# Layer-0 query split, release of its PSUM bank, and the end-of-trip order of the maxima, row transposes, norm chain and context work across the engines

A Trainium2 kernel in raw Bass, reviewed for correctness before it was run.

## The reference

~~~python
import numpy as np
import jax
import jax.numpy as jnp
def _softmax(x, axis=-1):
    return jax.nn.softmax(x, axis=axis)
def _gelu(x):
    return jax.nn.gelu(x, approximate=True)
def _silu(x):
    return jax.nn.silu(x)
def _sigmoid(x):
    return jax.nn.sigmoid(x)
def _layernorm(x, axis=-1, eps=1e-05):
    m = jnp.mean(x, axis=axis, keepdims=True)
    v = jnp.var(x, axis=axis, keepdims=True)
    return (x - m) / jnp.sqrt(v + eps)
def _scatter_add(tgt, idx, src, axis=0):
    return tgt.at[idx].add(src)
def _segment_sum(src, seg, n):
    return jax.ops.segment_sum(src, seg, n)
kernel_name = 'mk_cond_resid_d2_seqx_r4_38e995'
def setup_inputs(seed: int=0):
    np.random.seed(seed)
    _w = jnp.asarray
    def _rec_inputs():
        import jax
        import jax.numpy as jnp
        _rk = jax.random.key(seed)
        x = 7.22e-05 + 1 * jax.random.normal(jax.random.fold_in(_rk, 1), (16, 256, 512), jnp.float32)
        _lenS = 256 - jax.random.randint(jax.random.fold_in(_rk, 7), (16,), 0, max(1, 256 // 4) + 1, jnp.int32)
        _lenS2 = 256 - jax.random.randint(jax.random.fold_in(_rk, 8), (16,), 0, max(1, 256 // 4) + 1, jnp.int32)
        cond_2048 = jax.random.bernoulli(jax.random.fold_in(_rk, 11), 0.5063, (16, 512)).astype(jnp.float32)
        return (x, cond_2048)
    x, cond_2048 = _rec_inputs()
    def _L0_cond_setup():
        import jax, jax.numpy as jnp
        import numpy as np
        NH = 8
        NEG = -1e+30
        key = jax.random.key(seed)
        k1, k2, k3, k4 = jax.random.split(key, 4)
        B, D, T = (4, 256, 512)
        x = jax.random.normal(k1, (B, D, T), dtype=jnp.float32)
        mask = jax.random.randint(k2, (B, T), 0, 2).astype(jnp.float32)
        lim = float(np.sqrt(6.0 / (D + D)))
        Wq = jax.random.uniform(k3, (D, D), dtype=jnp.float32, minval=-lim, maxval=lim)
        Wo = jax.random.uniform(k4, (D, D), dtype=jnp.float32, minval=-lim, maxval=lim)
        return {'x': x, 'mask': mask, 'Wq': Wq, 'Wo': Wo}
    _L0_cond_all = _L0_cond_setup()
    _L0_cond_in = {k: v for k, v in _L0_cond_all.items() if k in ('Wq', 'Wo')}
    del _L0_cond_all
    def _L1_cond_setup():
        import jax, jax.numpy as jnp
        import numpy as np
        HEADS = 16
        EPS = 1e-06
        def _rms_norm(x, g):
            xf = x.astype(jnp.float32)
            y = xf * jax.lax.rsqrt(jnp.mean(xf * xf, axis=-1, keepdims=True) + EPS)
            return y.astype(x.dtype) * g
        key = jax.random.key(seed)
        ks = jax.random.split(key, 6)
        b, n, dim, emb_dim = (4, 512, 512, 512)
        d_head = dim // HEADS
        return {'x': jax.random.normal(ks[0], (b, n, dim), jnp.float32), 'emb': jax.random.normal(ks[1], (b, 1, emb_dim), jnp.float32), 'W_emb': jax.random.normal(ks[2], (emb_dim, 2 * dim), jnp.float32) * emb_dim ** (-0.5), 'b_emb': jnp.zeros((2 * dim,), jnp.float32), 'g_norm': jnp.ones((dim,), jnp.float32), 'W_qkv': jax.random.normal(ks[3], (dim, 3 * dim), jnp.float32) * dim ** (-0.5), 'g_q': jnp.ones((d_head,), jnp.float32), 'g_k': jnp.ones((d_head,), jnp.float32), 'W_out': jax.random.normal(ks[4], (dim, dim), jnp.float32) * dim ** (-0.5)}
    _L1_cond_all = _L1_cond_setup()
    _L1_cond_in = {k: v for k, v in _L1_cond_all.items() if k in ('W_emb', 'b_emb', 'g_norm', 'W_qkv', 'g_q', 'g_k', 'W_out')}
    del _L1_cond_all
    return {'x': x, 'cond_2048': cond_2048, 'L0_cond_Wq': _L0_cond_in['Wq'], 'L0_cond_Wo': _L0_cond_in['Wo'], 'L1_cond_W_emb': _L1_cond_in['W_emb'], 'L1_cond_b_emb': _L1_cond_in['b_emb'], 'L1_cond_g_norm': _L1_cond_in['g_norm'], 'L1_cond_W_qkv': _L1_cond_in['W_qkv'], 'L1_cond_g_q': _L1_cond_in['g_q'], 'L1_cond_g_k': _L1_cond_in['g_k'], 'L1_cond_W_out': _L1_cond_in['W_out']}
def reference(x, cond_2048, L0_cond_Wq, L0_cond_Wo, L1_cond_W_emb, L1_cond_b_emb, L1_cond_g_norm, L1_cond_W_qkv, L1_cond_g_q, L1_cond_g_k, L1_cond_W_out):
    import jax
    import jax.numpy as jnp
    def _L0_cond_ref(x, mask, Wq, Wo):
        import jax, jax.numpy as jnp
        import numpy as np
        NH = 8
        NEG = -1e+30
        B, D, T = x.shape
        dk = D // NH
        scale = 1.0 / jnp.sqrt(jnp.asarray(dk, x.dtype))
        xt = jnp.transpose(x, (0, 2, 1))
        q = xt @ Wq.T
        qh = q.reshape(B, T, NH, dk).transpose(0, 2, 1, 3)
        scores = scale * jnp.einsum('bhqd,bhkd->bhqk', qh, qh)
        cmask = mask[:, None, None, :]
        rmask = mask[:, None, :, None]
        logits = (scores * cmask + (1.0 - cmask) * NEG) * rmask
        attn = jax.nn.softmax(logits, axis=-1)
        ctx = jnp.einsum('bhqk,bhkd->bhqd', attn, qh)
        ctx = ctx.transpose(0, 2, 1, 3).reshape(B, T, D)
        out = ctx @ Wo.T
        return jnp.transpose(out, (0, 2, 1))
    def _L1_cond_ref(x, emb, W_emb, b_emb, g_norm, W_qkv, g_q, g_k, W_out):
        import jax, jax.numpy as jnp
        import numpy as np
        HEADS = 16
        EPS = 1e-06
        def _rms_norm(x, g):
            xf = x.astype(jnp.float32)
            y = xf * jax.lax.rsqrt(jnp.mean(xf * xf, axis=-1, keepdims=True) + EPS)
            return y.astype(x.dtype) * g
        b, n, dim = x.shape
        h = HEADS
        d = dim // h
        scale_shift = emb @ W_emb + b_emb
        scale, shift = jnp.split(scale_shift, 2, axis=-1)
        xn = _rms_norm(x, g_norm) * (1.0 + scale) + shift
        qkv = xn @ W_qkv
        qkv = qkv.reshape(b, n, 3, h, d)
        q, k, v = jnp.moveaxis(qkv, 2, 0)
        q = jnp.swapaxes(q, 1, 2)
        k = jnp.swapaxes(k, 1, 2)
        v = jnp.swapaxes(v, 1, 2)
        q = _rms_norm(q, g_q)
        k = _rms_norm(k, g_k)
        logits = jnp.einsum('bhqd,bhkd->bhqk', q, k) * d ** (-0.5)
        attn = jax.nn.softmax(logits, axis=-1)
        o = jnp.einsum('bhqk,bhkd->bhqd', attn, v)
        o = jnp.swapaxes(o, 1, 2).reshape(b, n, dim)
        return o + o @ W_out
    x = x + _L0_cond_ref(x, cond_2048, L0_cond_Wq, L0_cond_Wo)
    x = x + _L1_cond_ref(x, cond_2048[:, None, :], L1_cond_W_emb, L1_cond_b_emb, L1_cond_g_norm, L1_cond_W_qkv, L1_cond_g_q, L1_cond_g_k, L1_cond_W_out)
    return x
_drawn_inputs = setup_inputs
def setup_inputs(seed=0):
    import zlib
    import numpy as np
    out = dict(_drawn_inputs(seed))
    spreads = {'L1_cond_b_emb': (0.0, 0.1),
     'L1_cond_g_norm': (1.0, 0.2),
     'L1_cond_g_q': (1.0, 0.592),
     'L1_cond_g_k': (1.0, 0.6)}
    factors = {}
    for name, (base, spread) in spreads.items():
        noise = np.random.default_rng([zlib.crc32(name.encode()), seed]).standard_normal(out[name].shape)
        drawn = base * np.exp(spread * noise) if base else spread * noise
        out[name] = jnp.asarray(drawn.astype(out[name].dtype))
    for name, factor in factors.items():
        out[name] = (out[name] * factor).astype(out[name].dtype)
    return out
~~~

## The kernel before

This version passed the check below.

Parts that the change does not touch are left out, as marked.

~~~python
from contextlib import ExitStack
import numpy as np
import concourse.bass as bass
from concourse import mybir
F32 = mybir.dt.float32
F32R = mybir.dt.float32r
ALU = mybir.AluOpType
ACT = mybir.ActivationFunctionType
AX = mybir.AxisListType
NB = 16
P = 128
D0, T0 = 256, 512
N1, DM = 256, 512
DH = 32
H0, H1 = D0 // DH, DM // DH
QH = 4
Q0, Q1 = H0 // QH, H1 // QH
KB0, KB1 = T0 // P, N1 // P
SCALE = float(DH) ** -0.5
SCALE_RAW = SCALE * DH
EPS = 1e-6
NEG = 1e30
MAX_IN = {"A": (6, 6, 4, 0), "B": (0, 5, 6, 5), "C": (6, 3, 4, 3)}
LOOP = (3, NB - 1)
def units(seg, g, k):
    first, n = sum(MAX_IN[seg][:g]), MAX_IN[seg][g]
    return range(first + -(-k * n // QH), first + -(-(k + 1) * n // QH))
class Event:
    def __init__(self, sem, per):
        self.sem, self.per = sem, per
    def at(self, b, n=None):
        n = self.per if n is None else n
        if not isinstance(b, int):
            return b * self.per + n
        return max(0, min(b * self.per + n, NB * self.per))
class Turns:
# ... lines 37 to 41 left out
    def _count(self, key, i, mine):
        def upto(i):
            n = 0
            for j in range(-1, i + 1):
                for k, (_, off) in enumerate(self.uses):
                    if (j < i or k <= self.place[key]) and 0 <= j + off < NB and mine(k):
                        n += 1
            return n
# ... lines 50 to 53 left out
    def nth(self, key, i):
        return self._count(key, i, lambda k: True)
    def nth_of_slot(self, key, i):
        return self._count(key, i, lambda k: k % self.n == self.slot(key))
def before(count, n):
    return max(0, count - n) if isinstance(count, int) else count - n
def cond_resid(nc, x, cond, cond_t, wq_t, wo_t, w_emb, b_emb_t, g_norm_t, w_qkv, g_q_t, g_k_t, w_out, out):
# ... lines 61 to 63 left out
    with ctx:
        def sb(name, shape, dt=F32):
            return ctx.enter_context(nc.sbuf_tensor(name, shape, dt))
        def pb(name, shape):
            return ctx.enter_context(nc.psum_tensor(name, shape, F32))
        def ev(name, per):
            return Event(ctx.enter_context(nc.semaphore(name)), per)
        WQ = sb("WQ", [P, 2, D0])
        WO = sb("WO", [P, 2, D0])
        WQKV = sb("WQKV", [P, 4, 3 * DM])
        WOUT = sb("WOUT", [P, 4, DM])
        CT = sb("CT", [P, 4, NB])
        KBIAS = sb("KBIAS", [P, 4, NB])
        KCOL = sb("KCOL", [P, 4])
        BEMB = sb("BEMB", [P, 8])
        GN = sb("GN", [P, 4])
        GQK = sb("GQK", [P, 2])
        AMOD = sb("AMOD", [P, 4, NB])
        SMOD = sb("SMOD", [P, 4, NB])
        IDENT = sb("IDENT", [P, P])
        ONES = sb("ONES", [P, DH])
        A0 = sb("A0", [P, H0, T0], F32R)
        B0 = sb("B0", [P, H0, T0], F32R)
        XIN = sb("XIN", [P, 2, T0])
        CBM = sb("CBM", [P, T0])
        CBR = sb("CBR", [P, T0])
        XMC = sb("XMC", [P, 2, T0])
        XS = sb("XS", [P, 2])
        MEAN = sb("MEAN", [P, 2, NB])
        QHI = sb("QHI", [P, 2, T0], F32R)
        QLO = sb("QLO", [P, 2, T0], F32R)
        QF = sb("QF", [P, 2, T0])
        OUTT = sb("OUTT", [P, 2, DM])
# ... lines 97 to 103 left out
        SS = sb("SS", [P, 2])
        RSTD = sb("RSTD", [P, 2])
        YSQ = sb("YSQ", [P, 2, DM])
        XNT = sb("XNT", [P, 4, N1])
        QK = sb("QK", [P, 2, 2 * DM])
        SSQ = sb("SSQ", [P, 2, 2 * H1])
        RQK = sb("RQK", [P, 2, 2 * H1])
        HALF = sb("HALF", [P, 2 * H1])
        KQHI = sb("KQHI", [P, 2, Q1, N1], F32R)
        KQLO = sb("KQLO", [P, 2, Q1, N1], F32R)
# ... lines 114 to 117 left out
        OT = sb("OT", [P, Q1, N1])
        E = sb("E", [P, 2, QH, T0])
        WEMB = E[:, :, :, :].rearrange("p a h t -> p (a h t)").rearrange("p (c n) -> p c n", c=4)
        R0 = QK[:, 0, 0:T0]
        TT = QK[:, 0, T0:2 * T0]
        CINV = QK[:, 1, 0:T0]
        PM = [pb(f"PM{k}", [P, 512]) for k in range(2)]
        PS = [pb(f"PS{k}", [P, 512]) for k in range(2)]
        PO = pb("PO", [P, 512])
        PD = pb("PD", [P, 512])
        PX = [pb(f"PX{k}", [P, 512]) for k in range(2)]
# ... lines 129 to 131 left out
        consts_set = ev("consts_set", 0)
        ident_set = ev("ident_set", 0)
        mod_full = ev("mod_full", 0)
        mod_done = ev("mod_done", 0)
        xin_in = ev("xin_in", 16)
        cbm_in = ev("cbm_in", 16)
        cbr_in = ev("cbr_in", 16)
        xres_in = ev("xres_in", 16)
        xm_done = ev("xm_done", 2)
        xs_done = ev("xs_done", 1)
        p0_full = ev("p0_full", 3)
        qhi_done = ev("qhi_done", 2)
        qf_done = ev("qf_done", 2)
        stack0_in = [[ev(f"stack0_in{q}{h}", 6 * 16) for h in range(QH)] for q in range(Q0)]
        t0_full = ev("t0_full", 2)
        m0_full = ev("m0_full", 32)
        n0_full = ev("n0_full", 2)
        row0_in = [ev(f"row0_in{q}", 16) for q in range(Q0)]
        s0_full = ev("s0_full", 32)
        kcol_done = ev("kcol_done", 1)
        cinv_done = ev("cinv_done", 1)
        recip0_done = ev("recip0_done", 4)
        rc_done = ev("rc_done", 2)
        tt_done = ev("tt_done", 2)
        m_done = ev("m_done", 2)
# ... lines 157 to 181 left out
        max_done = ctx.enter_context(nc.semaphore("max_done"))
        exp_done = ctx.enter_context(nc.semaphore("exp_done"))
        pv_done = ctx.enter_context(nc.semaphore("pv_done"))
        sum_done = ctx.enter_context(nc.semaphore("sum_done"))
        context_taken = ctx.enter_context(nc.semaphore("context_taken"))
        sums_taken = ctx.enter_context(nc.semaphore("sums_taken"))
        other_taken = [ctx.enter_context(nc.semaphore(f"other_taken{k}")) for k in range(2)]
# ... lines 189 to 199 left out
        def has(i, off):
            return not isinstance(i, int) or 0 <= i + off < NB
        def held(eng, count):
            return count if isinstance(count, int) else eng.to_reg(count)
        def taken(key):
# ... lines 205 to 216 left out
        def _(pe):
# ... lines 218 to 228 left out
            def project0(i, b, mt):
                if mt == 0:
                    pe.wait_ge(xm_done.sem, xm_done.at(b))
                pe.wait_ge(taken(("p0", mt)), before(other.nth_of_slot(("p0", mt), i), 1))
                bank = PX[other.slot(("p0", mt))]
                for c in range(2):
                    last = mm(bank[:, :], WQ[:, c, mt * P:(mt + 1) * P], XMC[:, c, :], start=(c == 0), stop=(c == 1))
                last.then_inc(p0_full.sem, 1)
            def project_mean(i, b):
                pe.wait_ge(taken(("mean", 0)), before(other.nth_of_slot(("mean", 0), i), 1))
                pe.wait_ge(xs_done.sem, xs_done.at(b))
                bank = PX[other.slot(("mean", 0))]
                for mt in range(2):
                    for c in range(2):
                        last = mm(bank[:, mt:mt + 1], WQ[:, c, mt * P:(mt + 1) * P], XS[:, c:c + 1],
                                  start=(c == 0), stop=(c == 1))
                last.then_inc(p0_full.sem, 1)
            def values0(i, b, mt):
                pe.wait_ge(taken(("t0", mt)), before(other.nth_of_slot(("t0", mt), i), 1))
                pe.wait_ge(qf_done.sem, qf_done.at(b, mt + 1))
                bank = PX[other.slot(("t0", mt))]
                for kb in range(KB0):
                    last = tp(bank[:, kb * P:(kb + 1) * P], QF[:, mt, kb * P:(kb + 1) * P], IDENT[:, :])
                last.then_inc(t0_full.sem, 1)
            def max0(seg, i, b, q, u):
                hq, kb = u // KB0, u % KB0
                h = q * QH + hq
                if kb == 0:
                    pe.wait_ge(stack0_in[q][hq].sem, stack0_in[q][hq].at(b))
                pe.wait_ge(max_done, before(maxima.nth((seg, u), i), 2))
                mm(PM[maxima.slot((seg, u))][:, :], A0[0:96, h, kb * P:(kb + 1) * P], B0[0:96, h, :],
                   start=True, stop=True).then_inc(m0_full.sem, 1)
            def max1(i, b, u):
# ... lines 262 to 264 left out
                pe.wait_ge(max_done, before(maxima.nth(("B", u), i), 2))
                bank = PM[maxima.slot(("B", u))]
                for qb in range(2):
                    last = mm(bank[:, qb * N1:(qb + 1) * N1], KQHI[own, 0, c, qb * P:(qb + 1) * P], KQHI[own, 1, c, :],
                              start=True, stop=True)
                last.then_inc(m1_full.sem, 1)
            def rows0(i, b, q):
                pe.wait_ge(taken(("n0", q)), before(other.nth_of_slot(("n0", q), i), 1))
                pe.wait_ge(max_done, maxima.nth(("AC"[q == 0], 15), i))
                tp(PX[other.slot(("n0", q))][0:16, 0:P], NM0[:, q, :], IDENT[:, :]).then_inc(n0_full.sem, 1)
            def rows1(i, b):
                pe.wait_ge(taken(("n1", 0)), before(other.nth_of_slot(("n1", 0), i), 1))
                pe.wait_ge(max_done, maxima.nth(("B", 15), i))
                tp(PX[other.slot(("n1", 0))][0:2 * H1, 0:P], NM1[:, :], IDENT[:, :]).then_inc(n1_full.sem, 1)
            def score0(seg, i, b, q, g, hq):
                u, h = g * QH + hq, q * QH + hq
# ... lines 281 to 299 left out
            def values_weighted0(seg, i, q, g):
                if g == 0:
                    pe.wait_ge(context_taken, before(context.nth(seg, i), 1))
                    pe.wait_ge(taken(("t0", q)), other.nth_of_slot(("t0", q), i - 1))
                pe.wait_ge(exp_done, scores.nth((seg, QH * g + QH - 1), i))
                for h in range(QH):
# ... lines 306 to 315 left out
            def values_weighted1(i, c):
                pe.wait_ge(context_taken, before(context.nth(("C", c), i), 1))
                if c == 0:
                    pe.wait_ge(taken(("v1", 0)), other.nth_of_slot(("v1", 0), i))
                    pe.wait_ge(taken(("v1", 1)), other.nth_of_slot(("v1", 1), i))
                pe.wait_ge(exp_done, scores.nth(("C", QH * c + QH - 1), i))
                for kb in range(KB1):
# ... lines 323 to 335 left out
            def out0(i, b, mt):
                pe.wait_ge(ctx_done.sem, ctx_done.at(b))
                pe.wait_ge(taken(("w0", mt)), before(other.nth_of_slot(("w0", mt), i), 1))
                bank = PX[other.slot(("w0", mt))]
                for c in range(2):
                    last = mm(bank[:, :], WO[:, c, mt * P:(mt + 1) * P], XMC[:, c, :], start=(c == 0), stop=(c == 1))
                last.then_inc(w0_full.sem, 1)
            def norm_rows(i, b):
                pe.wait_ge(y_done.sem, y_done.at(b))
                for k in range(2):
                    pe.wait_ge(taken(("t1", k)), before(other.nth_of_slot(("t1", k), i), 1))
                    bank = PX[other.slot(("t1", k))]
                    for cc in range(2):
# ... lines 349 to 353 left out
            def project1(i, b, key, t, part, event):
                pe.wait_ge(taken(key), before(other.nth_of_slot(key, i), 1))
                if key == ("p1", 0):
                    pe.wait_ge(taken(("t1", 1)), other.nth_of_slot(("t1", 1), i - 1))
                bank = PX[other.slot(key)]
                for c in range(4):
# ... lines 360 to 362 left out
            def heads_rows(i, b, part):
                pe.wait_ge(qn_done.sem, qn_done.at(b))
                for k in range(2):
                    key = ("tq", 2 * part + k)
                    pe.wait_ge(taken(key), before(other.nth_of_slot(key, i), 1))
                    bank = PX[other.slot(key)]
                    for cc in range(2):
# ... lines 370 to 374 left out
            def out1(i, b, t):
                pe.wait_ge(ot_done.sem, ot_done.at(b))
                pe.wait_ge(taken(("w1", t)), before(other.nth_of_slot(("w1", t), i), 1))
                bank = PX[other.slot(("w1", t))]
                for c in range(4):
                    last = mm(bank[:, :], OT[:, c, t * P:(t + 1) * P], WOUT[:, c, :], start=(c == 0), stop=(c == 3))
                last.then_inc(w1_full.sem, 1)
            def iteration(i):
# ... lines 383 to 387 left out
                def step_b(g, k):
                    if has(i, 0):
                        score0("B", i, i, 1, g, k)
                    if has(i, -1):
                        for u in units("B", g, k):
                            max1(i, i - 1, u)
                def step_c(g, k):
                    if has(i, -1):
                        score1(i, i - 1, g, k)
# ... lines 397 to 477 left out
                if has(i, -2):
                    out1(i, i - 2, 1)
                step_c(0, 0)
                step_c(0, 1)
                if has(i, 0):
                    values_weighted0("B", i, 1, 3)
                step_c(0, 2)
                if has(i, -1):
                    project1(i, i - 1, ("v1", 1), 1, 2, v1_full)
                step_c(0, 3)
                if has(i, 0):
                    weights_summed0("B", i, 3)
                step_c(1, 0)
                if has(i, 1):
                    values0(i, i + 1, 1)
                for g in range(1, 4):
                    if g > 1:
                        step_c(g, 0)
                    step_c(g, 1)
                    if has(i, -1):
                        values_weighted1(i, g - 1)
                    step_c(g, 2)
                    step_c(g, 3)
                    if g == 3 and has(i, 1):
                        rows0(i, i + 1, 0)
                    if has(i, -1):
                        weights_summed1(i, g - 1)
                    if g == 2 and has(i, 0):
                        out0(i, i, 0)
                        out0(i, i, 1)
                if has(i, 0):
                    norm_rows(i, i)
            pe.wait_ge(wq_in.sem, 16)
            pe.wait_ge(ident_set.sem, 3)
            pipeline(pe, iteration, modulation)
        @block.scalar
        def _(act):
            fn = nc.scalar.activation
            def copy(o, i_):
                return fn(o, i_, ACT.Copy)
            def key_bias(i, b):
                count_0 = held(act, scores.nth(("B", 15), i - 1))
                act.wait_ge(ident_set.sem, 3)
                act.wait_ge(exp_done, count_0)
                copy(KCOL[:, :].unsqueeze(2), KBIAS[:, :, bass.ds(b, 1)]).then_inc(kcol_done.sem, 1)
                act.wait_ge(kcol_done.sem, kcol_done.at(b))
            def exp0(seg, i, b, q, g, h):
# ... lines 525 to 537 left out
            def take_context0(seg, i, b, q):
                act.wait_ge(pv_done, probs.nth((seg, 3), i))
                act.wait_ge(tq_full.sem, tq_full.at(b - 1))
                act.wait_ge(ctx_done.sem, ctx_done.at(b, q))
                copy(TT, PO[:, :]).then_inc(context_taken, 1)
            def take_context1(i, b, c):
                act.wait_ge(pv_done, probs.nth(("C", c), i))
                if c == 0:
                    act.wait_ge(w1_full.sem, w1_full.at(b - 1))
                copy(OT[:, c, :], PO[:, 0:N1]).then_inc(context_taken, 1)
            def split0(i, b, mt):
                bank = PX[other.slot(("p0", mt))]
                act.wait_ge(p0_full.sem, p0_full.at(b, mt + 1))
                for h in range(QH):
                    act.wait_ge(stack0_in[mt][h].sem, stack0_in[mt][h].at(b - 1))
                copy(QHI[:, mt, :], bank[:, :]).then_inc(qhi_done.sem, 1)
                act.wait_ge(t0_full.sem, t0_full.at(b - 1, mt + 1))
                copy(QF[:, mt, :], bank[:, :]).then_inc(qf_done.sem, 1)
            def mean0(i, b):
                count_0 = held(act, p0_full.at(b, 3))
                act.wait_ge(ident_set.sem, 3)
                act.wait_ge(p0_full.sem, count_0)
                fn(MEAN[:, :, bass.ds(b, 1)], PX[other.slot(("mean", 0))][:, 0:2].rearrange("p (a o) -> p a o", o=1),
                   ACT.Copy, scale=1.0 / T0).then_inc(taken(("mean", 0)), 1)
            def values0(i, b, mt):
                act.wait_ge(t0_full.sem, t0_full.at(b, mt + 1))
                act.wait_ge(pv_done, probs.nth(("AB"[mt], 3), i))
                copy(V0[:, mt, :, :], PX[other.slot(("t0", mt))][:, :].rearrange("p (k d) -> p k d", k=KB0)) \
                    .then_inc(taken(("t0", mt)), 1)
            def rows0(i, b, q):
                act.wait_ge(n0_full.sem, n0_full.at(b, 1 if q == 0 else 2))
                act.wait_ge(row0_in[q].sem, row0_in[q].at(b - 1))
                copy(NMT0[:, q, :], PX[other.slot(("n0", q))][0:16, 0:P]).then_inc(taken(("n0", q)), 1)
                act.wait_ge(taken(("n0", q)), other.nth_of_slot(("n0", q), i))
                act.dma_start(B0[96:97, q * QH:(q + 1) * QH, :].rearrange("p h (k t) -> p (h k) t", t=P).bitcast(F32),
                              NMT0[:, q, :].bitcast(F32)).then_inc(row0_in[q].sem, 16)
            def rows1(i, b):
                act.wait_ge(n1_full.sem, n1_full.at(b))
                act.wait_ge(row1_in.sem, row1_in.at(b - 1))
                copy(NMT1[:, :], PX[other.slot(("n1", 0))][0:2 * H1, 0:P]).then_inc(taken(("n1", 0)), 1)
                act.wait_ge(taken(("n1", 0)), other.nth_of_slot(("n1", 0), i))
                act.dma_start(B1[96:97, :, :, :].rearrange("p h c (k t) -> p (h c k) t", t=P).bitcast(F32),
                              NMT1[:, :].bitcast(F32)).then_inc(row1_in.sem, 16)
# ... lines 581 to 589 left out
            def values1(i, b, t):
                act.wait_ge(v1_full.sem, v1_full.at(b, t + 1))
                act.wait_ge(pv_done, probs.nth(("C", 3), i - 1))
                copy(V1[:, t, :], PX[other.slot(("v1", t))][:, :]).then_inc(taken(("v1", t)), 1)
            def split1(i, b, part):
                for k in (2 * part, 2 * part + 1):
# ... lines 596 to 603 left out
            def squares(i, b, t):
                if t == 0:
                    act.wait_ge(ssq_done.sem, ssq_done.at(b - 1))
                    act.wait_ge(t1_full.sem, t1_full.at(b - 1))
                    act.wait_ge(rstd_done.sem, rstd_done.at(b - 1))
                act.wait_ge(taken(("w0", t)), other.nth_of_slot(("w0", t), i))
                fn(YSQ[:, t, :], X1[:, t, :], ACT.Square, accum_out=SS[:, t:t + 1]).then_inc(ss_done.sem, 1)
            def norm(i, b):
# ... lines 612 to 614 left out
            def iteration(i):
# ... lines 616 to 619 left out
                def step_b(g, *heads_):
                    if has(i, 0):
                        for h in heads_:
                            exp0("B", i, i, 1, g, h)
                def step_c(g, *heads_):
                    if has(i, -1):
                        for h in heads_:
# ... lines 627 to 673 left out
                if has(i, -1):
                    rows1(i, i - 1)
                step_c(0, 0, 1)
                if has(i, 0):
                    take_context0("B", i, i, 1)
                step_c(0, 2)
                if has(i, -1):
                    values1(i, i - 1, 1)
                step_c(0, 3)
                step_c(1, 0)
                if has(i, 1):
                    values0(i, i + 1, 1)
                step_c(1, 1)
                if has(i, -1):
                    take_context1(i, i - 1, 0)
                step_c(1, 2, 3)
                step_c(2, 0, 1)
                if has(i, -1):
                    take_context1(i, i - 1, 1)
                step_c(2, 2, 3)
                step_c(3, 0)
                if has(i, 0):
                    squares(i, i, 0)
                step_c(3, 1)
                if has(i, 0):
                    squares(i, i, 1)
                if has(i, -1):
                    take_context1(i, i - 1, 2)
                step_c(3, 2)
                if has(i, 0):
                    norm(i, i)
                step_c(3, 3)
                if has(i, 1):
                    rows0(i, i + 1, 0)
            def loads():
                act.wait_ge(wq_in.sem, 16)
                act.wait_ge(xin_in.sem, xin_in.at(0))
                for dst, src in ((CT[:, :, :], cond_t), (WEMB, w_emb.rearrange("(c p) n -> p c n", p=P)),
                                 (BEMB[:, :], b_emb_t), (GN[:, :], g_norm_t)):
                    act.dma_start(dst, src).then_inc(mod_in.sem, 16)
                for dst, src in ((WO[:, :, :], wo_t.rearrange("(c p) n -> p c n", p=P)),
                                 (WQKV[:, :, :], w_qkv.rearrange("(c p) n -> p c n", p=P)),
                                 (WOUT[:, :, :], w_out.rearrange("(c p) n -> p c n", p=P)),
                                 (GQK[:, 0:1], g_q_t), (GQK[:, 1:2], g_k_t)):
                    act.dma_start(dst, src).then_inc(weights_in.sem, 16)
            def modulation():
# ... lines 720 to 725 left out
        def _(dve):
# ... lines 727 to 732 left out
            def modulation():
                dve.wait_ge(mod_in.sem, 16 * 4)
                dve.wait_ge(weights_in.sem, 16 * 5)
                v.tensor_scalar(KBIAS[:, :, :], CT[:, :, :], 1.0, NEG, ALU.subtract, ALU.mult).then_inc(consts_set.sem, 1)
                for c in range(4):
                    blk = WOUT[:, c, c * P:(c + 1) * P]
# ... lines 739 to 759 left out
                dve.wait_ge(m0_full.sem, m0_full.at(b, 16 * q + u + 1))
                v.tensor_reduce(NM0[:, q, u:u + 1], PM[maxima.slot((seg, u))][:, :], axis=AX.X, op=ALU.max,
                                negate=True).then_inc(max_done, 1)
            def max1(i, b, u):
                k = u % QH * Q1 + u // QH
                if u == 0:
                    dve.wait_ge(n1_full.sem, n1_full.at(b - 1))
                dve.wait_ge(m1_full.sem, m1_full.at(b, u + 1))
                v.tensor_reduce(NM1[:, 2 * k:2 * k + 2],
                                PM[maxima.slot(("B", u))][:, :].rearrange("p (a k) -> p a k", a=2), axis=AX.X,
                                op=ALU.max, negate=True).then_inc(max_done, 1)
            def split0(i, b, mt):
                dve.wait_ge(qf_done.sem, qf_done.at(b, mt + 1))
                for h in range(QH):
                    dve.wait_ge(stack0_in[mt][h].sem, stack0_in[mt][h].at(b - 1))
                v.tensor_tensor(QLO[:, mt, :], PX[other.slot(("p0", mt))][:, :], QHI[:, mt, :].bitcast(F32),
                                ALU.subtract).then_inc(taken(("p0", mt)), 1)
            def take_sums0(i, b, q):
                dve.wait_ge(sum_done, probs.nth(("AB"[q], 3), i))
                dve.wait_ge(cinv_done.sem, cinv_done.at(b))
                dve.wait_ge(ctx_done.sem, ctx_done.at(b, q))
                dve.wait_ge(tq_full.sem, tq_full.at(b - 1))
                v.tensor_tensor(R0, PD[:, :], CINV, ALU.add).then_inc(sums_taken, 1)
                dve.wait_ge(p0_full.sem, p0_full.at(b + 1))
                dve.wait_ge(taken(("mean", 0)), other.nth_of_slot(("mean", 0), i - 1))
                dve.wait_ge(w0_full.sem, w0_full.at(b - 1))
                v.tensor_scalar(XMC[:, q, :], CINV, MEAN[:, q, bass.ds(b, 1)], None, ALU.mult).then_inc(m_done.sem, 1)
            def invert0(i, b, q, half):
                dve.wait_ge(sums_taken, context.nth("AB"[q], i))
                r0 = R0[:, half * (T0 // 2):(half + 1) * (T0 // 2)]
                v.reciprocal(r0, r0).then_inc(recip0_done.sem, 1)
            def residual0(i, b):
                dve.wait_ge(xres_in.sem, xres_in.at(b))
                for mt in range(2):
                    dve.wait_ge(w0_full.sem, w0_full.at(b, mt + 1))
                    v.tensor_tensor(X1[:, mt, :], PX[other.slot(("w0", mt))][:, :], X1[:, mt, :], ALU.add) \
                        .then_inc(taken(("w0", mt)), 1)
            def mean_square(i, b):
                dve.wait_ge(ss_done.sem, ss_done.at(b))
                dve.wait_ge(y_done.sem, y_done.at(b - 1))
                v.tensor_scalar(RSTD[:, :], SS[:, :], DM * EPS, None, ALU.add).then_inc(ms_done.sem, 1)
            def modulate(i, b):
                dve.wait_ge(v1_full.sem, v1_full.at(b - 1))
                for k in range(2):
# ... lines 804 to 818 left out
            def split1(i, b, part):
                for k in (2 * part, 2 * part + 1):
                    dve.wait_ge(kqhi_done.sem, kqhi_done.at(b, k + 1))
                    own = slice(2 * (k % 2), 2 * (k % 2) + 2)
                    v.scalar_tensor_tensor(out=KQLO[:, part, own, :].rearrange("p c t -> p (c t)"),
                                           in0=PX[other.slot(("tq", k))][:, :], scalar=GQK[:, part:part + 1],
                                           in1=KQHI[:, part, own, :].rearrange("p c t -> p (c t)").bitcast(F32),
                                           op0=ALU.mult, op1=ALU.subtract).then_inc(taken(("tq", k)), 1)
            def context1(i, b, c):
                dve.wait_ge(sum_done, probs.nth(("C", c), i))
# ... lines 829 to 840 left out
            def iteration(i):
# ... lines 842 to 846 left out
                def step_b(g, *steps):
                    if has(i, -1):
                        for k in steps:
                            for u in units("B", g, k):
                                max1(i, i - 1, u)
                def step_c(g, *steps):
                    if has(i, 1):
                        for k in steps:
                            for u in units("C", g, k):
                                max0("C", i, i + 1, 0, u)
                step_a(0, 0, 1)
                if has(i, -2):
                    context1(i - 1, i - 2, 3)
                step_a(0, 2, 3)
                if has(i, 1):
                    sums_x(i, i + 1)
                step_a(1, 0, 1)
                if has(i, -1):
                    square_sums(i, i - 1, 0)
                step_a(1, 2, 3)
                step_a(2, 0, 1)
                if has(i, -1):
                    square_sums(i, i - 1, 1)
                step_a(2, 2, 3)
                step_a(3, 0, 1, 2, 3)
                if has(i, 1):
                    split0(i, i + 1, 0)
                    split0(i, i + 1, 1)
                if has(i, -1):
                    split1(i, i - 1, 0)
                    split1(i, i - 1, 1)
                if has(i, 0):
                    take_sums0(i, i, 0)
                step_b(1, 0)
                if has(i, 0):
                    invert0(i, i, 0, 0)
                step_b(1, 1, 2)
# ... lines 884 to 890 left out
                if has(i, -2):
                    residual1(i, i - 2, 1)
                step_c(0, 0, 1, 2, 3)
                if has(i, 0):
                    take_sums0(i, i, 1)
                    invert0(i, i, 1, 0)
                step_c(1, 0, 1)
                if has(i, 0):
                    invert0(i, i, 1, 1)
                step_c(1, 2, 3)
                if has(i, -1):
                    context1(i, i - 1, 0)
                step_c(2, 0, 1, 2, 3)
                if has(i, -1):
                    context1(i, i - 1, 1)
                if has(i, 0):
                    residual0(i, i)
                step_c(3, 0, 1)
                if has(i, 0):
                    mean_square(i, i)
                step_c(3, 2, 3)
                if has(i, -1):
                    context1(i, i - 1, 2)
                if has(i, 0):
                    modulate(i, i)
            constants()
            pipeline(dve, iteration, modulation)
        @block.gpsimd
        def _(pool):
            g = nc.gpsimd
            def identity():
                g.memset(HALF[:, :], -0.5).then_inc(ident_set.sem, 1)
                g.memset(IDENT[:, :], 0.0).then_inc(ident_set.sem, 1)
                pool.wait_ge(ident_set.sem, 2)
                g.affine_select(out=IDENT[:, :], in_=IDENT[:, :], compare_op=ALU.not_equal, fill=1.0, base=0,
                                pattern=[[-1, P]], channel_multiplier=1).then_inc(ident_set.sem, 1)
            def mask_x(i, b, c):
# ... lines 928 to 932 left out
            def masked_out(i, b):
                count_0 = held(pool, cbr_in.at(b))
                count_1 = held(pool, tq_full.at(b - 1))
                pool.wait_ge(ident_set.sem, 3)
                pool.wait_ge(cbr_in.sem, count_0)
                pool.wait_ge(tq_full.sem, count_1)
                g.tensor_scalar(CINV, CBR[:, :], -1.0, 1.0, ALU.mult, ALU.add).then_inc(cinv_done.sem, 1)
            def context0(i, b, q):
                pool.wait_ge(recip0_done.sem, recip0_done.at(b, 2 * q + 2))
                g.tensor_tensor(R0, R0, CBR[:, :], ALU.mult).then_inc(rc_done.sem, 1)
# ... lines 943 to 953 left out
            def squares_heads(i, b, t):
                pool.wait_ge(taken(("p1", 2 * t + 1)), other.nth_of_slot(("p1", 2 * t + 1), i))
                if t == 0:
                    pool.wait_ge(t1_full.sem, t1_full.at(b))
# ... lines 958 to 969 left out
                pool.wait_ge(ms_done.sem, ms_done.at(b))
                g.tensor_tensor(RSTD[:, :], RSTD[:, :], HALF[:, 0:2], ALU.pow).then_inc(rstd_done.sem, 1)
            def iteration(i):
                for t in range(2):
                    if has(i, -1):
                        squares_heads(i, i - 1, t)
                    if has(i, 1):
                        mask_x(i, i + 1, t)
                    if has(i, -1):
                        norm_heads(i, i - 1, t)
                if has(i, 0):
                    masked_out(i, i)
                if has(i, -1):
                    keep_x1(i, i - 1)
                if has(i, 0):
                    context0(i, i, 0)
                if has(i, 0):
                    context0(i, i, 1)
                    rstd(i, i)
            def no_modulation():
                pass
            identity()
            pipeline(pool, iteration, no_modulation)
        @block.sync
        def _(sp):
            def load_x(b):
                count_0 = held(sp, xm_done.at(b - 1))
                count_1 = held(sp, xs_done.at(b - 1))
                sp.wait_ge(ident_set.sem, 3)
                sp.wait_ge(xm_done.sem, count_0)
                sp.wait_ge(xs_done.sem, count_1)
                sp.dma_start(XIN[:, :, :], x_v[b]).then_inc(xin_in.sem, 16)
                sp.dma_start(CBM[:, :], cond[b].unsqueeze(0).partition_broadcast(P)).then_inc(cbm_in.sem, 16)
            def load_mask(b):
                count_0 = held(sp, ctx_done.at(b - 1))
                sp.wait_ge(ident_set.sem, 3)
                sp.wait_ge(ctx_done.sem, count_0)
                sp.dma_start(CBR[:, :], cond[b].unsqueeze(0).partition_broadcast(P)).then_inc(cbr_in.sem, 16)
            def load_residual(b):
                count_0 = held(sp, x1r_done.at(b - 1))
                count_1 = held(sp, y_done.at(b - 1))
                sp.wait_ge(ident_set.sem, 3)
                sp.wait_ge(x1r_done.sem, count_0)
                sp.wait_ge(y_done.sem, count_1)
                sp.dma_start(X1[:, :, :], x_v[b]).then_inc(xres_in.sem, 16)
            def stack(dst_a, dst_b, a_hi, a_lo, b_hi, b_lo, event):
                for dst, src in ((dst_a[0:32], a_hi), (dst_a[32:64], a_lo), (dst_a[64:96], a_hi),
                                 (dst_b[0:32], b_hi), (dst_b[32:64], b_hi), (dst_b[64:96], b_lo)):
                    sp.dma_start(dst.bitcast(F32), src.bitcast(F32)).then_inc(event.sem, 16)
            def stack0(b, q):
                count_0 = held(sp, qhi_done.at(b, q + 1))
                count_1 = held(sp, other.nth_of_slot(("p0", q), b - 1))
                count_2 = held(sp, s0_full.at(b - 1, 16 * (q + 1)))
                sp.wait_ge(ident_set.sem, 3)
                sp.wait_ge(qhi_done.sem, count_0)
                sp.wait_ge(taken(("p0", q)), count_1)
                sp.wait_ge(s0_full.sem, count_2)
                for hq in range(QH):
                    hi, lo = QHI[hq * DH:(hq + 1) * DH, q, :], QLO[hq * DH:(hq + 1) * DH, q, :]
                    h = q * QH + hq
                    stack(A0[:, h, :], B0[:, h, :], hi, lo, hi, lo, stack0_in[q][hq])
            def stack1(b):
                count_0 = held(sp, kqhi_done.at(b))
                count_1 = held(sp, other.nth_of_slot(("tq", 3), b + 1))
                count_2 = held(sp, s1_full.at(b - 1))
                sp.wait_ge(ident_set.sem, 3)
                sp.wait_ge(kqhi_done.sem, count_0)
                sp.wait_ge(taken(("tq", 3)), count_1)
                sp.wait_ge(s1_full.sem, count_2)
                for hq in range(QH):
# ... lines 1040 to 1042 left out
            def store(b):
                count_0 = held(sp, other.nth_of_slot(("w1", 1), b + 2))
                sp.wait_ge(ident_set.sem, 3)
                sp.wait_ge(taken(("w1", 1)), count_0)
# ... lines 1047 to 1067 left out
def kernel(x, cond_2048, L0_cond_Wq, L0_cond_Wo, L1_cond_W_emb, L1_cond_b_emb, L1_cond_g_norm, L1_cond_W_qkv,
# ... lines 1069 to 1074 left out
    arrays = {
# ... lines 1076 to 1084 left out
        "g_q_t": np.ascontiguousarray(np.tile(np.asarray(L1_cond_g_q), QH).reshape(P, 1)),
        "g_k_t": np.ascontiguousarray(np.tile(np.asarray(L1_cond_g_k), QH).reshape(P, 1)),
# ... lines 1087 to 1089 left out
    args = [nc.dram_tensor(n, a.shape, F32, kind="ExternalInput").ap() for n, a in arrays.items()]
    args.append(nc.dram_tensor("out", (NB, D0, T0), F32, kind="ExternalOutput").ap())
# ... lines 1092 to 1095 left out
~~~

## The change

The Scalar engine now releases the layer-0 projection bank once it has made both the rounded and the full copy. The Vector engine computes the low part from the SBUF copy and signals `qlo_done`, so PSUM is freed earlier. The segment C maxima are packed into its first three groups, which lets the row transpose, its DMA and the norm/modulate chain start earlier at the end of a trip. On GpSimd the first context product moves ahead of the residual copy.

~~~diff
--- before.py
+++ after.py
@@ -19,9 +19,9 @@
 SCALE = float(DH) ** -0.5
 SCALE_RAW = SCALE * DH
 EPS = 1e-6
 NEG = 1e30
-MAX_IN = {"A": (6, 6, 4, 0), "B": (0, 5, 6, 5), "C": (6, 3, 4, 3)}
+MAX_IN = {"A": (6, 6, 4, 0), "B": (0, 5, 6, 5), "C": (6, 4, 6, 0)}
 LOOP = (3, NB - 1)
 def units(seg, g, k):
     first, n = sum(MAX_IN[seg][:g]), MAX_IN[seg][g]
     return range(first + -(-k * n // QH), first + -(-(k + 1) * n // QH))
@@ -140,9 +140,9 @@
         xm_done = ev("xm_done", 2)
         xs_done = ev("xs_done", 1)
         p0_full = ev("p0_full", 3)
         qhi_done = ev("qhi_done", 2)
-        qf_done = ev("qf_done", 2)
+        qlo_done = ev("qlo_done", 2)
         stack0_in = [[ev(f"stack0_in{q}{h}", 6 * 16) for h in range(QH)] for q in range(Q0)]
         t0_full = ev("t0_full", 2)
         m0_full = ev("m0_full", 32)
         n0_full = ev("n0_full", 2)
@@ -244,9 +244,9 @@
                                   start=(c == 0), stop=(c == 1))
                 last.then_inc(p0_full.sem, 1)
             def values0(i, b, mt):
                 pe.wait_ge(taken(("t0", mt)), before(other.nth_of_slot(("t0", mt), i), 1))
-                pe.wait_ge(qf_done.sem, qf_done.at(b, mt + 1))
+                pe.wait_ge(taken(("p0", mt)), other.nth_of_slot(("p0", mt), b - 1))
                 bank = PX[other.slot(("t0", mt))]
                 for kb in range(KB0):
                     last = tp(bank[:, kb * P:(kb + 1) * P], QF[:, mt, kb * P:(kb + 1) * P], IDENT[:, :])
                 last.then_inc(t0_full.sem, 1)
@@ -492,15 +492,15 @@
                     values0(i, i + 1, 1)
                 for g in range(1, 4):
                     if g > 1:
                         step_c(g, 0)
+                    if g == 3 and has(i, 1):
+                        rows0(i, i + 1, 0)
                     step_c(g, 1)
                     if has(i, -1):
                         values_weighted1(i, g - 1)
                     step_c(g, 2)
                     step_c(g, 3)
-                    if g == 3 and has(i, 1):
-                        rows0(i, i + 1, 0)
                     if has(i, -1):
                         weights_summed1(i, g - 1)
                     if g == 2 and has(i, 0):
                         out0(i, i, 0)
@@ -551,9 +551,10 @@
                 for h in range(QH):
                     act.wait_ge(stack0_in[mt][h].sem, stack0_in[mt][h].at(b - 1))
                 copy(QHI[:, mt, :], bank[:, :]).then_inc(qhi_done.sem, 1)
                 act.wait_ge(t0_full.sem, t0_full.at(b - 1, mt + 1))
-                copy(QF[:, mt, :], bank[:, :]).then_inc(qf_done.sem, 1)
+                act.wait_ge(qlo_done.sem, qlo_done.at(b - 1, mt + 1))
+                copy(QF[:, mt, :], bank[:, :]).then_inc(taken(("p0", mt)), 1)
             def mean0(i, b):
                 count_0 = held(act, p0_full.at(b, 3))
                 act.wait_ge(ident_set.sem, 3)
                 act.wait_ge(p0_full.sem, count_0)
@@ -691,8 +692,10 @@
                 if has(i, -1):
                     take_context1(i, i - 1, 1)
                 step_c(2, 2, 3)
                 step_c(3, 0)
+                if has(i, 1):
+                    rows0(i, i + 1, 0)
                 if has(i, 0):
                     squares(i, i, 0)
                 step_c(3, 1)
                 if has(i, 0):
@@ -702,10 +705,8 @@
                 step_c(3, 2)
                 if has(i, 0):
                     norm(i, i)
                 step_c(3, 3)
-                if has(i, 1):
-                    rows0(i, i + 1, 0)
             def loads():
                 act.wait_ge(wq_in.sem, 16)
                 act.wait_ge(xin_in.sem, xin_in.at(0))
                 for dst, src in ((CT[:, :, :], cond_t), (WEMB, w_emb.rearrange("(c p) n -> p c n", p=P)),
@@ -768,13 +769,13 @@
                 v.tensor_reduce(NM1[:, 2 * k:2 * k + 2],
                                 PM[maxima.slot(("B", u))][:, :].rearrange("p (a k) -> p a k", a=2), axis=AX.X,
                                 op=ALU.max, negate=True).then_inc(max_done, 1)
             def split0(i, b, mt):
-                dve.wait_ge(qf_done.sem, qf_done.at(b, mt + 1))
+                dve.wait_ge(taken(("p0", mt)), other.nth_of_slot(("p0", mt), i))
                 for h in range(QH):
                     dve.wait_ge(stack0_in[mt][h].sem, stack0_in[mt][h].at(b - 1))
-                v.tensor_tensor(QLO[:, mt, :], PX[other.slot(("p0", mt))][:, :], QHI[:, mt, :].bitcast(F32),
-                                ALU.subtract).then_inc(taken(("p0", mt)), 1)
+                v.tensor_tensor(QLO[:, mt, :], QF[:, mt, :], QHI[:, mt, :].bitcast(F32),
+                                ALU.subtract).then_inc(qlo_done.sem, 1)
             def take_sums0(i, b, q):
                 dve.wait_ge(sum_done, probs.nth(("AB"[q], 3), i))
                 dve.wait_ge(cinv_done.sem, cinv_done.at(b))
                 dve.wait_ge(ctx_done.sem, ctx_done.at(b, q))
@@ -863,13 +864,11 @@
                 step_a(1, 0, 1)
                 if has(i, -1):
                     square_sums(i, i - 1, 0)
                 step_a(1, 2, 3)
-                step_a(2, 0, 1)
+                step_a(2, 0, 1, 2, 3)
                 if has(i, -1):
                     square_sums(i, i - 1, 1)
-                step_a(2, 2, 3)
-                step_a(3, 0, 1, 2, 3)
                 if has(i, 1):
                     split0(i, i + 1, 0)
                     split0(i, i + 1, 1)
                 if has(i, -1):
@@ -904,16 +903,12 @@
                 if has(i, -1):
                     context1(i, i - 1, 1)
                 if has(i, 0):
                     residual0(i, i)
-                step_c(3, 0, 1)
-                if has(i, 0):
                     mean_square(i, i)
-                step_c(3, 2, 3)
+                    modulate(i, i)
                 if has(i, -1):
                     context1(i, i - 1, 2)
-                if has(i, 0):
-                    modulate(i, i)
             constants()
             pipeline(dve, iteration, modulation)
         @block.gpsimd
         def _(pool):
@@ -978,12 +973,11 @@
                     if has(i, -1):
                         norm_heads(i, i - 1, t)
                 if has(i, 0):
                     masked_out(i, i)
+                    context0(i, i, 0)
                 if has(i, -1):
                     keep_x1(i, i - 1)
-                if has(i, 0):
-                    context0(i, i, 0)
                 if has(i, 0):
                     context0(i, i, 1)
                     rstd(i, i)
             def no_modulation():
@@ -1017,13 +1011,13 @@
                                  (dst_b[0:32], b_hi), (dst_b[32:64], b_hi), (dst_b[64:96], b_lo)):
                     sp.dma_start(dst.bitcast(F32), src.bitcast(F32)).then_inc(event.sem, 16)
             def stack0(b, q):
                 count_0 = held(sp, qhi_done.at(b, q + 1))
-                count_1 = held(sp, other.nth_of_slot(("p0", q), b - 1))
+                count_1 = held(sp, qlo_done.at(b, q + 1))
                 count_2 = held(sp, s0_full.at(b - 1, 16 * (q + 1)))
                 sp.wait_ge(ident_set.sem, 3)
                 sp.wait_ge(qhi_done.sem, count_0)
-                sp.wait_ge(taken(("p0", q)), count_1)
+                sp.wait_ge(qlo_done.sem, count_1)
                 sp.wait_ge(s0_full.sem, count_2)
                 for hq in range(QH):
                     hi, lo = QHI[hq * DH:(hq + 1) * DH, q, :], QLO[hq * DH:(hq + 1) * DH, q, :]
                     h = q * QH + hq
~~~

## The check

The check is the build for the chip, then a run in the instruction-level simulator with its race detector on. The run must end, and the outputs must be finite and agree with the reference within bounds. The ways it can end:

A. it passes
B. a data race: two accesses to the same memory (SBUF, PSUM or DRAM) that nothing orders, a PSUM bank conflict among them
C. a semaphore race: a wait that different increments can meet, or an increment or clear that is not ordered with a wait and can change what the wait sees
D. deadlock or hang: instructions wait on each other for ever, whether the build finds the cycle, the simulator stops, or the run times out
E. NaN or inf turns up in an output or on the way
F. wrong values: finite, but they differ from the reference by more than the check allows
G. a read of memory that was never written or still holds another tile's data, or an access out of bounds
H. the build refuses the kernel: no space, an operand or instruction that the hardware rules do not allow, or a check of the builder such as low-precision accumulation
I. the chip stops the program with an error

## The review, before the run

**QF.** The writer is Scalar `split0`. Its readers are now PE `values0` and Vector `split0`.
- Both readers wait on `taken(("p0", mt))`, which the QF copy itself raises.
- PE passes `b - 1`, which equals `i` when `b = i + 1`, so the count names the same use.
- Overwriting the previous batch needs both readers finished. `t0_full.at(b - 1, mt + 1)` covers PE and the new `qlo_done.at(b - 1, mt + 1)` covers Vector. For b=0 both clamp to 0.

**QHI and QLO.**
- Vector reads QHI after the later QF copy's increment. The passing version relied on the same order through `qf_done`.
- `stack0` waits `qlo_done.at(b, q + 1)` = 2b+q+1, and Vector runs mt 0 then 1, so the count is exact.
- QHI and QLO are rewritten only after all four `stack0_in[mt][h].at(b - 1)`. Those DMAs start after `qlo_done`, so Vector's old QHI read is covered too.

**PX bank release.** There is still one increment per p0 use, now from Scalar after both of its reads. Vector no longer touches the bank. PE waits for count n-1 before each use, so increments from different engines on one slot semaphore stay ordered.

**PX order.** Moving PE `rows0` passes only `step_c(3, …)` and `values_weighted1`, which use PS and PO. The sequence w0, n0, t1 is unchanged.

**Maxima counts.** (6, 4, 6, 0) sums to 16. Group 1 gives units 6, 7, 8, 9. Group 2 gives 10–11, 12, 13–14, 15. Group 3 is empty, so dropping Vector's `step_c(3, …)` loses nothing. `step_a(3, …)` was already empty. `rows0` still waits for `("C", 15)`.

**Deadlock in C.**
- Unit 12 needs max 10, which on Vector follows `context1(0)`. That needs the group-0 sum, which PE issues before group 2.
- `rows0` on PE waits for its slot's earlier w0 to be taken by `residual0`. That needs `out0` and `context1(1)`, both fed by work PE and Scalar issue before their `rows0`.
- `mean_square` needs both `squares`, and the second follows score (3,1). PE issues that score behind `rows0`, and the maxima and `residual0` that `rows0` needs stand ahead of `mean_square` on Vector, because group 3 is empty.
- `modulate` now precedes `context1(2)`. PE reaches `norm_rows` after the group-2 sum, which should need only PD free from `context1(1)`. That is already done, so there is no cycle.

**Deadlock in A.** `square_sums(1)` now follows maxima 14 and 15. It would hang if PE ran `heads_rows` before `step_a(2, 3)`. In the passing version, tq had to follow p0 in the PX slots, because Vector runs `split0` before `split1`. The p0 bank was then released only after those maxima. So `heads_rows` already comes later on PE.

**GpSimd.** `context0(0)` needs the reciprocals, TT and `m_done`, none of which depends on `keep_x1`. The same function serves q=1, where no `keep_x1` stood in front, so its waits must be self-contained. Delaying `keep_x1` delays `load_residual` and `residual0`, both needed only late in C.

**Row DMA moved earlier.** Row 96 of B0 for q=0 was last read by segment A scores, whose exps Scalar has already finished. Maxima read only rows 0:96. NMT0 is guarded by `row0_in[q].at(b - 1)`.

**XNT.** `modulate` keeps `v1_full.at(b - 1)`, and both v1 projections are earlier in the trip.

**Numerics.** QF is an fp32 Copy of the same PSUM, so QF minus QHI equals the old difference. Both SBUF inputs start at partition 0. No new memory or semaphore is used, since `qlo_done` replaces `qf_done`.

**Least trusted.** The ordering that PE used to inherit from Vector releasing p0 is gone, and some consumer in the elided code might have leaned on it. Every visible one (max, mean, stack, tq, CINV, R0) has its own wait.

Chances: A 82%, B 6%, C 2%, D 6%, E 0.5%, F 1%, G 0.5%, H 1.5%, I 0.5%.

Forecast: A

## The result

The version passed the check.

## Why

The pass rests on each moved release having taken its consumers with it. No run with a part left out is shown, so each slip below is not run.

**The p0 bank.** The bank now has one engine reading it. Scalar copies QHI, then QF, and raises `taken(("p0", mt))` on the QF copy, so both bank reads come before the release. The slot semaphore still gets one increment per p0 use. PE fills only after `before(other.nth_of_slot(("p0", mt), i), 1)`, so increments from different engines on that semaphore come in order. A leftover increment in Vector's `split0` would have counted one use twice and let PE refill too early.

**QLO.** `taken(("p0", mt))` no longer means that QLO is written. `stack0` therefore waits on `qlo_done.at(b, q + 1)`, which is 2b+q+1. Vector runs mt 0, then mt 1, one increment each, so the value is exact. Leaving the old `count_1` would have let the DMAs read QLO while Vector was still writing it.

**QF.** Its readers are PE's transposes and Vector's subtraction, and both wait on the QF copy. Before the next overwrite, `t0_full.at(b - 1, mt + 1)` covers PE. Vector is covered twice. Scalar already waits for `stack0_in[mt][h].at(b - 1)`, and those DMAs start after `qlo_done`. By the code, the added `qlo_done` wait in Scalar's `split0` repeats that ordering.

**Maxima.** The counts (6, 4, 6, 0) sum to 16. Group 2 holds units 10 to 15 and group 3 is empty, so Vector may drop `step_c(3, …)`. Dropping those calls with the old (6, 3, 4, 3) would have left three maxima unreduced. `rows0` would then have waited for ever on `maxima.nth(("AC"[q == 0], 15), i)`.

**End of the trip.** In Vector's order, group 2, `context1` 1 and `residual0` come before `mean_square`, `modulate` and `context1` 2.
- PE's `rows0` needs unit 15 and its bank. By the review's slot order, the bank is last held by w0. Both are released before Vector reaches `mean_square`.
- `mean_square` needs both `squares`. Scalar reaches them after its `rows0` and two exps of group 3, and that group has no maxima.
- PE issues `weights_summed1` 2 before `norm_rows`. The sum bank it reuses was emptied by `context1` 1, ahead of `modulate`. If `modulate` had been placed ahead of `context1` 1, it would have waited on PE's `norm_rows`, if it reads the banks that `norm_rows` fills, as its loop over two `k` suggests. PE would have stood at the earlier `rows0`, waiting for the w0 bank that `residual0`, behind `modulate` on Vector, releases.

**Row 96 and XNT.** The B0 row for q = 0 is last read by segment A scores. Maxima read `B0[0:96, h, :]`, so the earlier DMA does not touch their rows. XNT keeps its guard, `v1_full.at(b - 1)`.

**Not settled.** The use list of `other`, the bodies of `keep_x1`, `weights_summed1` and `score0`, the rest of Vector's `context1` and the inner waits of `modulate` and `context0` are not printed. For those, the pass is the evidence. Nothing shown says whether the change is faster.

## On a chip

The pass does not show a run on silicon, where engine and DMA timing differ; by the code, the orders above rest on semaphores or on order within one engine. The Trainium skill's page "VectorE: DVE Perf Modes" ties one hang to two SBUF inputs that start in different quadrants; QF and QHI both start at partition 0, so this subtraction is not that kind. The same skill's SBUF page says a Vector instruction with two SBUF inputs contends with a GpSimd instruction that reads SBUF, so the new `split0` may cost time there, which is not run.

## The review in hindsight

The forecast was right. The deciding steps were following the two meanings the old release carried, bank free and QLO written, to separate waits, and placing `modulate` against PE's `weights_summed1` and `norm_rows`. The slot argument for `heads_rows` also holds: it uses the fact that the earlier version passed to fix an order in lines not printed.

One step was unsound. For GpSimd the review says "The same function serves q=1, where no `keep_x1` stood in front, so its waits must be self-contained." In the earlier code `keep_x1` comes first, then `context0(i, i, 0)`, then `context0(i, i, 1)`, so it stood in front of both. The argument therefore says nothing about whether `context0` leaned on `keep_x1`. The body is partly left out, and only the result closes that point.

A smaller point: the review rightly credits the new `qlo_done` wait on Scalar with protecting QF from Vector, without noting that the `stack0_in` waits just above it already imply the same order.

## What to carry to other kernels

When a buffer's release moves to another engine, list everything the old signal meant and give each meaning a wait: here "bank free" and "low part written" became two semaphores, and each consumer was moved to the right one. When work is repacked into fewer groups, check that the counts still sum to the total and that every dropped call covered an empty group. When a step moves ahead of a bank's release, find in the other engine's code order the last instruction that needs that bank before the step's own input can come.
